# Building the bf16 identity, block-expansion and tie-break constants on GpSimd instead of loading them by DMA

A Trainium2 kernel in raw Bass, reviewed for correctness before it was run.

## The reference

~~~python
import numpy as np
import jax
import jax.numpy as jnp
def _softmax(x, axis=-1):
    return jax.nn.softmax(x, axis=axis)
def _gelu(x):
    return jax.nn.gelu(x, approximate=True)
def _silu(x):
    return jax.nn.silu(x)
def _sigmoid(x):
    return jax.nn.sigmoid(x)
def _layernorm(x, axis=-1, eps=1e-05):
    m = jnp.mean(x, axis=axis, keepdims=True)
    v = jnp.var(x, axis=axis, keepdims=True)
    return (x - m) / jnp.sqrt(v + eps)
def _scatter_add(tgt, idx, src, axis=0):
    return tgt.at[idx].add(src)
def _segment_sum(src, seg, n):
    return jax.ops.segment_sum(src, seg, n)
kernel_name = 'mk_decoder_postln_d1_seqx_r8_509149'
def setup_inputs(seed: int=0):
    np.random.seed(seed)
    _w = jnp.asarray
    def _rec_inputs():
        import jax
        import jax.numpy as jnp
        _rk = jax.random.key(seed)
        x = -0.0003929 + 0.9999 * jax.random.normal(jax.random.fold_in(_rk, 1), (4, 256, 256), jnp.float32)
        _lenS = 256 - jax.random.randint(jax.random.fold_in(_rk, 7), (4,), 0, max(1, 256 // 4) + 1, jnp.int32)
        _lenS2 = 256 - jax.random.randint(jax.random.fold_in(_rk, 8), (4,), 0, max(1, 256 // 4) + 1, jnp.int32)
        _ctx_2048P = jax.random.normal(jax.random.fold_in(_rk, 11), (4, 16, 256), jnp.float32)
        _ctx_2048c = jax.random.dirichlet(jax.random.fold_in(_rk, 511), 0.3 * jnp.ones((16,), jnp.float32), (4, 256))
        _ctx_2048t = jnp.einsum('bsk,bkd->bsd', _ctx_2048c, _ctx_2048P)
        _ctx_2048t = _ctx_2048t * jax.lax.rsqrt(jnp.mean(jnp.square(_ctx_2048t)) + 1e-12) * 0.953939
        ctx_2048 = -0.000514642 + 1.00011 * (_ctx_2048t + 0.3 * jax.random.normal(jax.random.fold_in(_rk, 611), (4, 256, 256), jnp.float32))
        _validS = jnp.arange(256)[None, :] < _lenS[:, None]
        _validS2 = jnp.arange(256)[None, :] < _lenS2[:, None]
        _causal = jnp.tril(jnp.ones((256, 256), dtype=bool))
        mask_BxSxS2_ff0 = jnp.where(jnp.ones((4, 256, 256), dtype=bool), 0.0, -1000000000.0).astype(jnp.float32)
        return (x, ctx_2048, mask_BxSxS2_ff0)
    x, ctx_2048, mask_BxSxS2_ff0 = _rec_inputs()
    def _L0_attn_setup():
        import jax, jax.numpy as jnp
        import numpy as np
        HIDDEN = 256
        N_HEADS = 16
        N_KV_HEADS = 2
        HEAD_DIM = 128
        THETA = 10000.0
        SCALE = 0.08838834764831845
        SOFTCAP = 30.0
        def apply_rotary_emb(x, theta=THETA):
            B, S, H, D = x.shape
            inv_freq = 1.0 / theta ** (jnp.arange(0, D, 2, dtype=jnp.float32) / D)
            t = jnp.arange(S, dtype=jnp.float32)
            freqs = jnp.outer(t, inv_freq)
            cos = jnp.cos(freqs)[None, :, None, :]
            sin = jnp.sin(freqs)[None, :, None, :]
            x1, x2 = (x[..., :D // 2], x[..., D // 2:])
            out = jnp.concatenate([x1 * cos - x2 * sin, x1 * sin + x2 * cos], axis=-1)
            return out.astype(x.dtype)
        key = jax.random.key(seed)
        k1, k2, k3 = jax.random.split(key, 3)
        B, S = (2, 256)
        qkv_out = (N_HEADS + 2 * N_KV_HEADS) * HEAD_DIM
        hidden_states = jax.random.normal(k1, (B, S, HIDDEN), dtype=jnp.float32)
        Wqkv = jax.random.normal(k2, (HIDDEN, qkv_out), dtype=jnp.float32) * HIDDEN ** (-0.5)
        Wo = jax.random.normal(k3, (N_HEADS * HEAD_DIM, HIDDEN), dtype=jnp.float32) * (N_HEADS * HEAD_DIM) ** (-0.5)
        return {'hidden_states': hidden_states, 'Wqkv': Wqkv, 'Wo': Wo}
    _L0_attn_all = _L0_attn_setup()
    _L0_attn_in = {k: v for k, v in _L0_attn_all.items() if k in ('Wqkv', 'Wo')}
    del _L0_attn_all
    def _L0_xattn_setup():
        import jax, jax.numpy as jnp
        import numpy as np
        NUM_HEADS = 16
        EPS = 1e-08
        def _dyn_quant(x):
            s = jnp.maximum(jnp.max(jnp.abs(x), axis=-1, keepdims=True) / 127.0, EPS)
            q = jnp.clip(jnp.round(x / s), -127.0, 127.0)
            return (q, s)
        def _quant_weight(w):
            s = jnp.maximum(jnp.max(jnp.abs(w), axis=1, keepdims=True) / 127.0, EPS)
            q = jnp.clip(jnp.round(w / s), -127.0, 127.0)
            return (q, s)
        def _w8a8_linear(x, w, b):
            qx, sx = _dyn_quant(x)
            qw, sw = _quant_weight(w)
            y = jnp.einsum('bnc,oc->bno', qx, qw) * (sx * sw[:, 0])
            return y + b
        key = jax.random.key(seed)
        ks = jax.random.split(key, 9)
        B, N, L, C = (2, 512, 64, 256)
        sc = 0.02
        return {'x': jax.random.normal(ks[0], (B, N, C), jnp.float32), 'cond': jax.random.normal(ks[1], (B, L, C), jnp.float32), 'mask': jnp.zeros((B, N, L), jnp.float32), 'wq': jax.random.normal(ks[2], (C, C), jnp.float32) * sc, 'bq': jnp.zeros((C,), jnp.float32), 'wk': jax.random.normal(ks[3], (C, C), jnp.float32) * sc, 'bk': jnp.zeros((C,), jnp.float32), 'wv': jax.random.normal(ks[4], (C, C), jnp.float32) * sc, 'bv': jnp.zeros((C,), jnp.float32), 'wo': jax.random.normal(ks[5], (C, C), jnp.float32) * sc, 'bo': jnp.zeros((C,), jnp.float32)}
    _L0_xattn_all = _L0_xattn_setup()
    _L0_xattn_in = {k: v for k, v in _L0_xattn_all.items() if k in ('wq', 'bq', 'wk', 'bk', 'wv', 'bv', 'wo', 'bo')}
    del _L0_xattn_all
    def _L0_ffn_setup():
        import jax, jax.numpy as jnp
        import numpy as np
        N_BLOCKS = 16
        BLOCK_SIZE = 64
        TOP_K = N_BLOCKS // 4
        key = jax.random.key(seed)
        k1, k2, k3, k4, k5 = jax.random.split(key, 5)
        in_f, out_f = (256, 1024)
        x = jax.random.normal(k1, (2, 512, in_f), dtype=jnp.float32)
        Wr = jax.random.normal(k2, (N_BLOCKS, in_f), dtype=jnp.float32) * in_f ** (-0.5)
        br = jnp.zeros((N_BLOCKS,), dtype=jnp.float32)
        W1 = jax.random.normal(k3, (out_f, in_f), dtype=jnp.float32) * in_f ** (-0.5)
        W2 = jax.random.normal(k4, (in_f, out_f), dtype=jnp.float32) * out_f ** (-0.5)
        return {'x': x, 'Wr': Wr, 'br': br, 'W1': W1, 'W2': W2}
    _L0_ffn_all = _L0_ffn_setup()
    _L0_ffn_in = {k: v for k, v in _L0_ffn_all.items() if k in ('Wr', 'br', 'W1', 'W2')}
    del _L0_ffn_all
    return {'x': x, 'ctx_2048': ctx_2048, 'mask_BxSxS2_ff0': mask_BxSxS2_ff0, 'L0_attn_Wqkv': _L0_attn_in['Wqkv'], 'L0_attn_Wo': _L0_attn_in['Wo'], 'L0_xattn_wq': _L0_xattn_in['wq'], 'L0_xattn_bq': _L0_xattn_in['bq'], 'L0_xattn_wk': _L0_xattn_in['wk'], 'L0_xattn_bk': _L0_xattn_in['bk'], 'L0_xattn_wv': _L0_xattn_in['wv'], 'L0_xattn_bv': _L0_xattn_in['bv'], 'L0_xattn_wo': _L0_xattn_in['wo'], 'L0_xattn_bo': _L0_xattn_in['bo'], 'L0_ffn_Wr': _L0_ffn_in['Wr'], 'L0_ffn_br': _L0_ffn_in['br'], 'L0_ffn_W1': _L0_ffn_in['W1'], 'L0_ffn_W2': _L0_ffn_in['W2']}
def reference(x, ctx_2048, mask_BxSxS2_ff0, L0_attn_Wqkv, L0_attn_Wo, L0_xattn_wq, L0_xattn_bq, L0_xattn_wk, L0_xattn_bk, L0_xattn_wv, L0_xattn_bv, L0_xattn_wo, L0_xattn_bo, L0_ffn_Wr, L0_ffn_br, L0_ffn_W1, L0_ffn_W2):
    import jax
    import jax.numpy as jnp
    def _L0_attn_ref(hidden_states, Wqkv, Wo):
        import jax, jax.numpy as jnp
        import numpy as np
        HIDDEN = 256
        N_HEADS = 16
        N_KV_HEADS = 2
        HEAD_DIM = 128
        THETA = 10000.0
        SCALE = 0.08838834764831845
        SOFTCAP = 30.0
        def apply_rotary_emb(x, theta=THETA):
            B, S, H, D = x.shape
            inv_freq = 1.0 / theta ** (jnp.arange(0, D, 2, dtype=jnp.float32) / D)
            t = jnp.arange(S, dtype=jnp.float32)
            freqs = jnp.outer(t, inv_freq)
            cos = jnp.cos(freqs)[None, :, None, :]
            sin = jnp.sin(freqs)[None, :, None, :]
            x1, x2 = (x[..., :D // 2], x[..., D // 2:])
            out = jnp.concatenate([x1 * cos - x2 * sin, x1 * sin + x2 * cos], axis=-1)
            return out.astype(x.dtype)
        B, S, _ = hidden_states.shape
        q_size = N_HEADS * HEAD_DIM
        kv_size = N_KV_HEADS * HEAD_DIM
        qkv = hidden_states @ Wqkv
        xq = qkv[..., :q_size].reshape(B, S, N_HEADS, HEAD_DIM)
        xk = qkv[..., q_size:q_size + kv_size].reshape(B, S, N_KV_HEADS, HEAD_DIM)
        xv = qkv[..., q_size + kv_size:].reshape(B, S, N_KV_HEADS, HEAD_DIM)
        xq = apply_rotary_emb(xq)
        xk = apply_rotary_emb(xk)
        rep = N_HEADS // N_KV_HEADS
        xk = jnp.repeat(xk, rep, axis=2)
        xv = jnp.repeat(xv, rep, axis=2)
        logits = jnp.einsum('bqhd,bkhd->bhqk', xq, xk) * SCALE
        logits = SOFTCAP * jnp.tanh(logits / SOFTCAP)
        causal = jnp.tril(jnp.ones((S, S), dtype=bool))
        logits = jnp.where(causal[None, None], logits, jnp.float32(-1e+30))
        scores = jax.nn.softmax(logits, axis=-1)
        out = jnp.einsum('bhqk,bkhd->bqhd', scores, xv).reshape(B, S, N_HEADS * HEAD_DIM)
        return out @ Wo
    def _L0_xattn_ref(x, cond, mask, wq, bq, wk, bk, wv, bv, wo, bo):
        import jax, jax.numpy as jnp
        import numpy as np
        NUM_HEADS = 16
        EPS = 1e-08
        def _dyn_quant(x):
            s = jnp.maximum(jnp.max(jnp.abs(x), axis=-1, keepdims=True) / 127.0, EPS)
            q = jnp.clip(jnp.round(x / s), -127.0, 127.0)
            return (q, s)
        def _quant_weight(w):
            s = jnp.maximum(jnp.max(jnp.abs(w), axis=1, keepdims=True) / 127.0, EPS)
            q = jnp.clip(jnp.round(w / s), -127.0, 127.0)
            return (q, s)
        def _w8a8_linear(x, w, b):
            qx, sx = _dyn_quant(x)
            qw, sw = _quant_weight(w)
            y = jnp.einsum('bnc,oc->bno', qx, qw) * (sx * sw[:, 0])
            return y + b
        B, N, C = x.shape
        L = cond.shape[1]
        H = NUM_HEADS
        D = C // H
        inv_sqrt_d = np.float32(1.0 / np.sqrt(D))
        q = _w8a8_linear(x, wq, bq).reshape(B, N, H, D).transpose(0, 2, 1, 3)
        k = (cond @ wk.T + bk).reshape(B, L, H, D).transpose(0, 2, 1, 3)
        v = (cond @ wv.T + bv).reshape(B, L, H, D).transpose(0, 2, 1, 3)
        scores = jnp.einsum('bhnd,bhld->bhnl', q, k) * inv_sqrt_d + mask[:, None]
        attn = jax.nn.softmax(scores, axis=-1)
        o = jnp.einsum('bhnl,bhld->bhnd', attn, v)
        o = o.transpose(0, 2, 1, 3).reshape(B, N, C)
        return _w8a8_linear(o, wo, bo)
    def _L0_ffn_ref(x, Wr, br, W1, W2):
        import jax, jax.numpy as jnp
        import numpy as np
        N_BLOCKS = 16
        BLOCK_SIZE = 64
        TOP_K = N_BLOCKS // 4
        x_shape = x.shape
        in_f = x_shape[-1]
        xf = x.reshape(-1, in_f)
        n = xf.shape[0]
        prob = jax.nn.softmax(xf @ Wr.T + br, axis=-1)
        _, idx = jax.lax.top_k(prob, TOP_K)
        mask = jnp.zeros((n, N_BLOCKS), dtype=xf.dtype)
        mask = mask.at[jnp.arange(n)[:, None], idx].set(1.0)
        W1b = W1.reshape(N_BLOCKS, BLOCK_SIZE, in_f)
        h = jnp.einsum('nf,ibf->nib', xf, W1b)
        h = jax.nn.gelu(h, approximate=False) * mask[:, :, None]
        W2b = W2.reshape(in_f, N_BLOCKS, BLOCK_SIZE)
        y = jnp.einsum('nib,fib->nf', h, W2b)
        return y.reshape(x_shape)
    x = _layernorm(x + _L0_attn_ref(x, L0_attn_Wqkv, L0_attn_Wo), axis=-1)
    x = _layernorm(x + _L0_xattn_ref(x, ctx_2048, mask_BxSxS2_ff0, L0_xattn_wq, L0_xattn_bq, L0_xattn_wk, L0_xattn_bk, L0_xattn_wv, L0_xattn_bv, L0_xattn_wo, L0_xattn_bo), axis=-1)
    x = _layernorm(x + _L0_ffn_ref(x, L0_ffn_Wr, L0_ffn_br, L0_ffn_W1, L0_ffn_W2), axis=-1)
    return x
_drawn_inputs = setup_inputs
def setup_inputs(seed=0):
    import zlib
    import numpy as np
    out = dict(_drawn_inputs(seed))
    spreads = {'L0_xattn_bq': (0.0, 0.8),
     'L0_xattn_bk': (0.0, 0.8),
     'L0_xattn_bv': (0.0, 0.1),
     'L0_xattn_bo': (0.0, 0.1),
     'L0_ffn_br': (0.0, 0.1)}
    factors = {'L0_xattn_wq': 8.0, 'L0_xattn_wk': 5.937}
    for name, (base, spread) in spreads.items():
        noise = np.random.default_rng([zlib.crc32(name.encode()), seed]).standard_normal(out[name].shape)
        drawn = base * np.exp(spread * noise) if base else spread * noise
        out[name] = jnp.asarray(drawn.astype(out[name].dtype))
    for name, factor in factors.items():
        out[name] = (out[name] * factor).astype(out[name].dtype)
    return out
~~~

## The kernel before

This version passed the check below.

Parts that the change does not touch are left out, as marked.

~~~python
from contextlib import ExitStack
import ml_dtypes
import numpy as np
import concourse.bass as bass
from concourse import mybir
F32 = mybir.dt.float32
F32R = mybir.dt.float32r
BF16 = mybir.dt.bfloat16
ACT = mybir.ActivationFunctionType
ALU = mybir.AluOpType
AX_X = mybir.AxisListType.X
P = 128
B, T, C = 4, 256, 256
TT = T // P
CK = C // P
NH, NKV, HD = 16, 2, 128
PAIRS = NH // 2
QUADS = NH // 4
SCALE = 0.08838834764831845
SOFTCAP = 30.0
XH, XD = 16, C // 16
XPAIRS = XH // 2
XW = 2 * XD
NBLK, BLK, TOPK = 16, 64, 4
HID = NBLK * BLK
HT = HID // P
EPS_LN, EPS_Q, QMAX = 1e-5, 1e-8, 127.0
ROUND = 12582912.0
NBANK = 7
NEAR = 3
PIECES = 5
PW = (NH + 2 * NKV) * HD // PIECES
def attention_ops(b):
    ops = [("split_x", b, 0), ("rot", b, 0), ("val", b, 0)]
    for s in range(PAIRS + 6):
        if s < PAIRS:
            ops.append(("rot", b, s + 1))
        j = s - 2
        if 0 <= j < PAIRS:
            ops.append(("near", b, j))
            if j % 2:
                ops.append(("far", b, j // 2))
        j = s - 4
# ... lines 44 to 51 left out
def rest_ops(b):
    ops = [("ctx", b, 0), ("ctx", b, 1), ("quant_x", b, 0), *(("turn_k", b, i) for i in range(QUADS)),
           ("turn_x", b, 0), ("query", b, 0), ("turn_q", b, 0)]
    for hp in range(XPAIRS + 1):
        if hp < XPAIRS:
            ops.append(("xscore", b, hp))
        if hp % 2 == 0 and hp + 2 < XPAIRS:
            ops.append(("turn_q", b, hp // 2 + 1))
        if hp >= 1:
# ... lines 61 to 75 left out
def make_plan():
    plan = []
    for op in attention_ops(0):
        kind, _, i = op
        if kind == "rot" and i == 0:
            plan += [("piece", 0, 0), ("piece", 0, 1)]
        if kind == "rot" and i % 2 and i < PAIRS - 1:
            plan.append(("piece", 0, (i + 3) // 2))
        if kind == "proj" and i == 0:
            plan += [("prep", 0, 0), ("prep", 0, 1)]
        plan.append(op)
# ... lines 87 to 89 left out
BANKS = {"rot": 1, "val": 1, "near": 1, "far": 1, "mix": 1, "turn": 1, "ctx": 1, "turn_x": 1, "query": 1,
         "turn_k": 1, "turn_q": 1, "xscore": 2, "turn_p": 1, "xmix": 1, "turn_o": 1, "turn_ox": 1,
         "outproj": 1, "turn_z": 1, "route": 1, "turn_r": 1, "turn_m": 1, "hidden": HT, "ffn": 1,
         "prep": 2}
PER = {"x_hi": 1, "x_lo": 1, "roped": 3 * (PAIRS + 1), "rotated": PAIRS + 1, "values": 1,
       "capped": PAIRS + QUADS, "expd": PAIRS + QUADS, "causal": PAIRS + QUADS, "attn_rec": NH,
       "attn": NH, "attn_T": PAIRS, "projected": PAIRS,
       "ln1": 8, "ln2": 11, "ln3": 8, "rstd1": 1, "rstd2": 1, "rstd3": 1,
       "kv": 8, "quant_y": 7, "quant_o": 7, "y_T": 1, "query": 5, "k_T": QUADS, "q_T": QUADS,
       "xmasked": 5 * XPAIRS, "xexp": 4 * XPAIRS, "probs_T_even": XPAIRS, "probs_T_odd": XPAIRS,
       "xout": QUADS, "xattn": 2 * TT, "o_T": 1, "z_T": 1, "logits": 1, "route": 11, "route_exp": 1,
       "mask_T": 1, "gelu": HT // 2, "masked": HT // 2, "stored": 16}
def build_decoder(nc, x, xT, ctxT, mask, wqkv, wo, wkvT, xwq, xwo, xbias, wrT, br, w1T, w2T,
                  cos, sin, ident, identb, pick, before, out):
    plan = make_plan()
    where = {}
    n_uses = 0
    for kind, b, i in plan:
        for k in range(BANKS.get(kind, 0)):
            where[kind, b, i, k] = n_uses
            n_uses += 1
    used = sorted(where, key=where.get)
    with ExitStack() as ctx:
        def sb(name, shape, dt=F32, parts=P):
            return ctx.enter_context(nc.sbuf_tensor(name, [parts, *shape], dt))
        def sem(name):
            return ctx.enter_context(nc.semaphore(name))
        banks = [ctx.enter_context(nc.psum_tensor(f"bank{i}", [P, 512], F32)) for i in range(NBANK)]
        acc = ctx.enter_context(nc.psum_tensor("acc", [P, TT, C], F32))
# ... lines 119 to 122 left out
        wkv_s = sb("wkv_s", [CK, 2 * C])
        w1_s = sb("w1_s", [CK, HID])
        w2_s = sb("w2_s", [HT, C])
        wr_s = sb("wr_s", [CK, NBLK])
        br_s = sb("br_s", [1], parts=NBLK)
        xw_T = sb("xw_T", [2, CK, C], BF16)
        xw_scale = sb("xw_scale", [2, C])
        bias_s = sb("bias_s", [4, C])
        cos_s, sin_s = sb("cos_s", [T]), sb("sin_s", [T])
        ident_s = sb("ident_s", [P])
        identb_s = sb("identb_s", [P], BF16)
        ones = sb("ones", [P])
        pick_s = sb("pick_s", [HT, P], BF16, parts=NBLK)
        before_s = sb("before_s", [NBLK, NBLK], BF16)
        half = sb("half", [TT])
        xT_s, x_s = sb("xT_s", [CK, T]), sb("x_s", [TT, C])
        x_hi, x_lo = sb("x_hi", [CK, T], F32R), sb("x_lo", [CK, T], F32R)
        rope_t = sb("rope_t", [2, 2, T])
        q_T = sb("q_T", [4, 2, T])
        k_T = sb("k_T", [NKV, T])
        v_s = sb("v_s", [TT, NKV, HD + 1])
        p_near = sb("p_near", [NEAR, 2, T])
        p_far = sb("p_far", [2, 4, P])
        a_rec = sb("a_rec", [2, 2])
        a_s = sb("a_s", [2, TT, 2, HD])
        a_T = sb("a_T", [2, 2, T])
        y1 = sb("y1", [TT, C])
        ctx_s = sb("ctx_s", [CK, T])
        mask_s = sb("mask_s", [TT, T])
        parts = sb("parts", [TT, XH, 4, XD], F32R)
        kS = sb("kS", [QUADS, 2, T], F32R)
        qS = sb("qS", [2, 2, T], F32R)
        xv_s = sb("xv_s", [TT, XH, XW])
        xs = sb("xs", [2, 4, T])
        xmax, xneg = sb("xmax", [2, 4]), sb("xneg", [2, 4])
# ... lines 158 to 165 left out
        z_T = sb("z_T", [CK, T])
        lg_T = sb("lg_T", [T], parts=NBLK)
        r_max, r_sum, r_rec = sb("r_max", [TT]), sb("r_sum", [TT]), sb("r_rec", [TT])
        r_in, prob = sb("r_in", [TT, NBLK]), sb("prob", [TT, NBLK])
        above = sb("above", [TT, NBLK, NBLK], BF16)
        equal = sb("equal", [TT, NBLK, NBLK], BF16)
        rank = sb("rank", [TT, NBLK])
        keep = sb("keep", [TT, NBLK], BF16)
        keep_T = sb("keep_T", [T], BF16, parts=NBLK)
        flat = stage[:].rearrange("p a c n -> p (a c n)")
        g_T = flat[:, 0:HT * T].rearrange("p (t n) -> p t n", t=HT)
        h3, y3 = (flat[:, (HT + CK * n) * T:(HT + CK * (n + 1)) * T].rearrange("p (t c) -> p t c", t=TT)
                  for n in range(2))
        stats = [sb(f"stats{n}", [TT, 6]) for n in (1, 2, 3)]
        moments = [sb(f"moments{n}", [TT, 2]) for n in (1, 2, 3)]
        var_eps = [sb(f"var_eps{n}", [TT]) for n in (1, 2, 3)]
        rstd = [sb(f"rstd{n}", [TT]) for n in (1, 2, 3)]
        sig = {name: sem(name) for name in PER}
        filled = sem("filled")
        x_in, xtok_in, ctx_in, mask_in = sem("x_in"), sem("xtok_in"), sem("ctx_in"), sem("mask_in")
        piece_in = [sem(f"piece_in{i}") for i in range(PIECES)]
        tables_in, wkv_in, xw_in, xbias_in = sem("tables_in"), sem("wkv_in"), sem("xw_in"), sem("xbias_in")
        wo_in, ffn_in, route_in = sem("wo_in"), sem("ffn_in"), sem("route_in")
        piece_hi, piece_lo = sem("piece_hi"), sem("piece_lo")
        ones_set, bias_scaled = sem("ones_set"), sem("bias_scaled")
        quant_w, scale_diag, xw_T_done, xw_scale_done = (sem("quant_w"), sem("scale_diag"),
                                                         sem("xw_T_done"), sem("xw_scale_done"))
        def count(name, b, i=0):
            return b * PER[name] + i + 1
        def wait_for(eng, name, b, i=0):
            if b >= 0:
                eng.wait_ge(sig[name], count(name, b, i))
        def bank(kind, b, i=0, k=0):
            return banks[where[kind, b, i, k] % NBANK]
        def wait_filled(eng, kind, b, i=0, k=0):
            if b >= 0:
                eng.wait_ge(filled, where[kind, b, i, k] + 1)
# ... lines 203 to 223 left out
        def _(sp):
            rows = lambda a: a.rearrange("(k p) n -> p k n", p=P)
            order = [PIECES - 1, *range(PIECES - 1)]
            def load_x(b):
                if b >= 1:
                    wait_for(sp, "x_lo", b - 1)
                sp.dma_start(xT_s[:], rows(xT[b])).then_inc(x_in, 16)
            def load_tokens(b):
                wait_for(sp, "ln1", b - 1, 7)
                sp.dma_start(x_s[:], rows(x[b])).then_inc(xtok_in, 16)
            def load_context(b):
                wait_filled(sp, "ctx", b - 1, 1)
                sp.dma_start(ctx_s[:], rows(ctxT[b])).then_inc(ctx_in, 16)
            def load_mask(b):
                wait_for(sp, "xmasked", b - 1, 5 * XPAIRS - 2)
                sp.dma_start(mask_s[:], rows(mask[b])).then_inc(mask_in, 16)
            load_x(0)
            sp.dma_start(stage[:, 0], rows(wqkv[:, order[0] * PW:(order[0] + 1) * PW])).then_inc(piece_in[0], 16)
            sp.dma_start(cos_s[:], cos).then_inc(tables_in, 16)
            sp.dma_start(sin_s[:], sin).then_inc(tables_in, 16)
            sp.dma_start(ident_s[:], ident).then_inc(tables_in, 16)
            sp.dma_start(identb_s[:], identb).then_inc(tables_in, 16)
            for n, c in enumerate(order[1:], start=1):
                if n >= 3:
                    sp.wait_ge(piece_lo, n - 2)
                sp.dma_start(stage[:, n % 3], rows(wqkv[:, c * PW:(c + 1) * PW])).then_inc(piece_in[n], 16)
            sp.dma_start(wo_s[:], rows(wo)).then_inc(wo_in, 16)
            load_tokens(0)
            for w, a in enumerate((xwq, xwo)):
                sp.dma_start((z, y1)[w][:], rows(a)).then_inc(xw_in, 16)
            sp.dma_start(bias_s[:].rearrange("p a c -> p (a c)"), xbias.partition_broadcast(P)).then_inc(xbias_in, 16)
            sp.dma_start(wkv_s[:], rows(wkvT)).then_inc(wkv_in, 16)
            load_context(0)
            load_mask(0)
            load_x(1)
            sp.dma_start(w1_s[:], rows(w1T)).then_inc(ffn_in, 16)
            sp.dma_start(w2_s[:], rows(w2T)).then_inc(ffn_in, 16)
            sp.dma_start(wr_s[:], rows(wrT)).then_inc(route_in, 16)
            sp.dma_start(br_s[:], br).then_inc(route_in, 16)
            sp.dma_start(pick_s[:], pick).then_inc(route_in, 16)
            sp.dma_start(before_s[:].rearrange("p i j -> p (i j)"), before).then_inc(route_in, 16)
            for b in range(B):
                if b + 1 < B:
                    load_tokens(b + 1)
                    load_context(b + 1)
                    if b + 2 < B:
                        load_x(b + 2)
                    load_mask(b + 1)
                wait_for(sp, "ln3", b, 7)
                sp.dma_start(rows(out[b]), y3).then_inc(sig["stored"], 16)
            sp.wait_ge(sig["stored"], 16 * B)
        @block.tensor
        def _(pe):
# ... lines 277 to 282 left out
            def three_pass(ps, lhs, rhs, k, last):
                for n, (i, j) in enumerate(((0, 0), (0, 1), (1, 0))):
                    ins = mm(ps, lhs[i], rhs[j], start=(k == 0 and n == 0), stop=(last and n == 2))
                return ins
            def rot(b, i):
# ... lines 288 to 290 left out
                for m in range(2):
                    c0 = (NH + m if i == 0 else 2 * i - 2 + m) * HD
                    for k in range(CK):
                        w = [a[:, k, c0:c0 + HD] for a in (wq_hi, wq_lo)]
                        ins = three_pass(ps[:, m * T:(m + 1) * T], w, [x_hi[:, k, :], x_lo[:, k, :]], k, k == CK - 1)
                ins.then_inc(filled, 1)
            def val(b):
                ps = claim("val", b)
                wait_for(pe, "x_lo", b)
                c0 = (NH + NKV) * HD
                for t in range(TT):
                    for k in range(CK):
                        xk = [a[:, k, t * P:(t + 1) * P] for a in (x_hi, x_lo)]
                        w = [a[:, k, c0:c0 + NKV * HD] for a in (wq_hi, wq_lo)]
                        ins = three_pass(ps[:, t * C:(t + 1) * C], xk, w, k, k == CK - 1)
                ins.then_inc(filled, 1)
# ... lines 307 to 313 left out
                wait_for(pe, "rotated", b, 2 * i + 2)
                s = (2 * i) % 4
                mm(ps[:].rearrange("p (h q) -> p h q", h=4), k_T[:, i // 2, P:T],
                   q_T[:, s:s + 2, :, P:T].rearrange("p a h q -> p (a h) q"),
                   start=True, stop=True).then_inc(filled, 1)
            def mix(b, i):
                j, t = divmod(i, 2)
                ps = claim("mix", b, i)
                wait_for(pe, "values", b)
                wait_for(pe, "causal", b, tile_at["near", j])
                if t:
                    wait_for(pe, "causal", b, tile_at["far", j // 2])
                if b == 0 and i == 0:
                    pe.wait_ge(ones_set, 5)
                for m in range(2):
                    o = ps[:, m * (HD + 1):(m + 1) * (HD + 1)]
                    ins = mm(o, p_near[:, j % NEAR, m, t * P:(t + 1) * P], v_s[:, 0, j // 4, :],
                             start=True, stop=(t == 0))
                    if t:
                        ins = mm(o, p_far[:, (j // 2) % 2, 2 * (j % 2) + m, :], v_s[:, 1, j // 4, :],
                                 start=False, stop=True)
                ins.then_inc(filled, 1)
            def turn(b, j):
                ps = claim("turn", b, j)
                wait_for(pe, "attn", b, 2 * j + 1)
                for m in range(2):
# ... lines 340 to 342 left out
            def proj(b, j):
# ... lines 344 to 348 left out
                for t in range(TT):
                    for m in range(2):
                        ins = mm(acc[:, t, :], a_T[:, j % 2, m, t * P:(t + 1) * P], wo_s[:, 2 * j + m, :],
                                 start=(j == 0 and t == 0 and m == 0), stop=(j == PAIRS - 1 and m == 1),
                                 skip_group_check=True)
                ins.then_inc(sig["projected"], 1)
            def prep(i):
                ps = claim("prep", 0, i, 0)[:].bitcast(BF16)
                pe.wait_ge(quant_w, 7 * (i + 1))
                for k in range(CK):
                    for o in range(CK):
                        ins = transpose(ps[:, k * C + o * P:k * C + (o + 1) * P], q_int[:, o, k * P:(k + 1) * P],
                                        identb_s[:])
                ins.then_inc(filled, 1)
                ps = claim("prep", 0, i, 1)
                pe.wait_ge(scale_diag, CK * (i + 1))
                if i == 0:
                    pe.wait_ge(ones_set, 5)
                for o in range(CK):
                    ins = mm(ps[:, o * P:(o + 1) * P], ones[:], q_tmp[:, o, 0:P], start=True, stop=True)
                ins.then_inc(filled, 1)
            def context(b, t):
                ps = claim("ctx", b, t)
                pe.wait_ge(ctx_in, 16 * (b + 1))
                pe.wait_ge(wkv_in, 16)
                for k in range(CK):
                    ins = mm(ps[:, :], ctx_s[:, k, t * P:(t + 1) * P], wkv_s[:, k, :], start=(k == 0), stop=(k == CK - 1))
                ins.then_inc(filled, 1)
            def turn_ints(kind, b, signal):
                ps = claim(kind, b)[:].bitcast(BF16)
                wait_for(pe, signal, b, 6)
                for k in range(CK):
                    for t in range(TT):
                        ins = transpose(ps[:, k * T + t * P:k * T + (t + 1) * P], q_int[:, t, k * P:(k + 1) * P],
                                        identb_s[:])
                ins.then_inc(filled, 1)
            def int_product(kind, b, signal, w):
# ... lines 386 to 426 left out
            def xmix(b, g):
# ... lines 428 to 431 left out
                for k in range(TT):
                    for m in range(4):
                        ins = mm(ps[XW * m:XW * (m + 1), 0:T], xv_s[:, k, 4 * g + m, :], xp_T[:, m // 2, m % 2, k, :],
                                 start=(k == 0), stop=(k == TT - 1))
                ins.then_inc(filled, 1)
# ... lines 437 to 441 left out
                ins.then_inc(filled, 1)
            def turn_z(b):
                ps = claim("turn_z", b)
                wait_for(pe, "ln2", b, 10)
                for k in range(CK):
                    for t in range(TT):
                        ins = transpose(ps[:, k * T + t * P:k * T + (t + 1) * P], z[:, t, k * P:(k + 1) * P], ident_s[:])
                ins.then_inc(filled, 1)
            def route(b):
                ps = claim("route", b)
                wait_for(pe, "z_T", b)
                if b == 0:
                    pe.wait_ge(route_in, 64)
                for k in range(CK):
                    ins = mm(ps[0:NBLK, 0:T], wr_s[:, k, :], z_T[:, k, :], start=(k == 0), stop=(k == CK - 1))
                ins.then_inc(filled, 1)
            def turn_r(b):
                ps = claim("turn_r", b)
                wait_for(pe, "logits", b)
                for t in range(TT):
                    ins = transpose(ps[:, t * NBLK:(t + 1) * NBLK], lg_T[:, t * P:(t + 1) * P],
                                    ident_s[0:NBLK, 0:NBLK])
                ins.then_inc(filled, 1)
            def turn_m(b):
                ps = claim("turn_m", b)[:].bitcast(BF16)
                wait_for(pe, "route", b, 10)
                for t in range(TT):
                    ins = transpose(ps[0:NBLK, t * P:(t + 1) * P], keep[:, t, :], identb_s[:])
                ins.then_inc(filled, 1)
            def hidden(b):
                if b == 0:
                    pe.wait_ge(ffn_in, 32)
                for i in range(HT // 2):
                    ps = claim("hidden", b, 0, 2 * i)
                    for m in range(2):
# ... lines 477 to 481 left out
                    wait_for(pe, "mask_T", b)
                    for m in range(2):
                        ins = mm(ps[:, m * T:(m + 1) * T], pick_s[:, 2 * i + m, :], keep_T[:], start=True, stop=True)
                    ins.then_inc(filled, 1)
            def ffn(b):
                ps = claim("ffn", b)
                wait_for(pe, "masked", b, HT // 2 - 1)
                for t in range(TT):
                    for n in range(HT):
                        ins = mm(ps[:, t * C:(t + 1) * C], g_T[:, n, t * P:(t + 1) * P], w2_s[:, n, :],
                                 start=(n == 0), stop=(n == HT - 1))
                ins.then_inc(filled, 1)
            pe.wait_ge(tables_in, 64)
            for kind, b, i in plan:
                if kind == "rot":
                    rot(b, i)
                elif kind == "val":
                    val(b)
                elif kind == "near":
                    near(b, i)
                elif kind == "far":
                    far(b, i)
                elif kind == "mix":
                    mix(b, i)
                elif kind == "turn":
# ... lines 507 to 544 left out
        def _(act):
# ... lines 546 to 557 left out
            def val(b):
                wait_filled(act, "val", b)
                wait_filled(act, "mix", b - 1, NH - 1)
                copy(v_s[:, :, :, 0:HD], bank("val", b)[:].rearrange("p (t g d) -> p t g d", t=TT, g=NKV))\
                    .then_inc(sig["values"], 1)
            def score(kind, b, i):
# ... lines 564 to 605 left out
            def hidden(b):
                wait_filled(act, "ffn", b - 1)
                for i in range(HT // 2):
                    wait_filled(act, "hidden", b, 0, 2 * i)
                    activation(g_T[:, 2 * i:2 * i + 2, :].rearrange("p t n -> p (t n)"),
                               bank("hidden", b, 0, 2 * i)[:], ACT.Gelu).then_inc(sig["gelu"], 1)
            for kind, b, i in plan:
# ... lines 613 to 641 left out
                elif kind == "turn_z":
                    wait_filled(act, "hidden", b - 1, 0, HT - 1)
                    evacuate(z_T[:].rearrange("p k q -> p (k q)"), bank(kind, b)[:], kind, b, 0, 0, "z_T")
                elif kind == "route":
                    wait_filled(act, kind, b)
                    activation(lg_T[:], bank(kind, b)[0:NBLK, 0:T], ACT.Identity, bias=br_s[:])\
                        .then_inc(sig["logits"], 1)
                elif kind == "turn_r":
                    route_exp(b)
                elif kind == "turn_m":
                    evacuate(keep_T[:], bank(kind, b)[0:NBLK, :].bitcast(BF16)[:, 0:T], kind, b, 0, 0, "mask_T")
                elif kind == "hidden":
                    hidden(b)
        @block.vector
        def _(dve):
            v = nc.vector
            def steps(semaphore, base):
                n = [base]
                def do(ins):
                    ins.then_inc(semaphore, 1)
# ... lines 662 to 693 left out
            def mix(b, i):
# ... lines 695 to 698 left out
                else:
                    wait_filled(dve, "turn", b, j - 2)
                ps = bank("mix", b, i)[:, 0:2 * (HD + 1)].rearrange("p (h d) -> p h d", h=2)
                rec = a_rec[:, i % 2, :].unsqueeze(2)
                v.reciprocal(rec, ps[:, :, HD:HD + 1]).then_inc(sig["attn_rec"], 1)
                wait_for(dve, "attn_rec", b, i)
                v.tensor_tensor(a_s[:, j % 2, t], ps[:, :, 0:HD], rec.to_broadcast([P, 2, HD]), ALU.mult)\
                    .then_inc(sig["attn"], 1)
            def layer_norm(n, b, do, done, h, y):
# ... lines 708 to 713 left out
                done()
                do(v.tensor_scalar(var_eps[n][:], moments[n][:, :, 1], EPS_LN, None, ALU.add))
                dve.wait_ge(sig[f"rstd{n + 1}"], b + 1)
                for t in range(TT):
# ... lines 718 to 726 left out
            def quantise(src, do, done):
# ... lines 728 to 737 left out
                done()
                do(v.tensor_scalar(q_int[:], q_tmp[:], ROUND, None, ALU.subtract))
            def prep(i):
                src = (z, y1)[i]
# ... lines 742 to 747 left out
                for o in range(CK):
                    v.tensor_scalar(q_tmp[:, o, 0:P], ident_s[:], q_scale[:, o:o + 1], None, ALU.mult)\
                        .then_inc(scale_diag, 1)
                factor = XD ** -0.5 if i == 0 else 1.0
                dve.wait_ge(filled, where["prep", 0, i, 1] + 1)
                v.tensor_scalar(xw_scale[:, i, :], bank("prep", 0, i, 1)[:, 0:C], factor, None, ALU.mult)\
                    .then_inc(xw_scale_done, 1)
                if i == 0:
                    dve.wait_ge(xbias_in, 16)
                    v.tensor_scalar(bias_s[:, 0, :], bias_s[:, 0, :], factor, None, ALU.mult).then_inc(bias_scaled, 1)
            def context(b, t):
                do, done = steps(sig["kv"], b * PER["kv"] + 4 * t)
# ... lines 760 to 767 left out
                do(v.tensor_tensor(q_tmp[:, t, :], ps[:, 0:C], bias_s[:, 1, :], ALU.add))
                do(v.tensor_tensor(xv_s[:, t, :, 0:XD], ps[:, C:2 * C].rearrange("p (h c) -> p h c", h=XH),
                                   bias_s[:, 2, :].rearrange("p (h c) -> p h c", h=XH), ALU.add))
                done()
                k = q_tmp[:, t, :].rearrange("p (h c) -> p h c", h=XH).unsqueeze(2).to_broadcast([P, XH, 2, XD])
                do(v.tensor_copy(parts[:, t, :, 0:4:2, :], k))
                done()
# ... lines 775 to 786 left out
            def query(b):
                wait_filled(dve, "query", b)
                if b == 0:
                    dve.wait_ge(xw_scale_done, 2)
                    dve.wait_ge(bias_scaled, 1)
                do, done = steps(sig["query"], b * PER["query"])
                dequantise(bank("query", b), 0, do)
# ... lines 794 to 796 left out
                wait_filled(dve, "turn_k", b, QUADS - 1)
                q = q_tmp[:].rearrange("p t (h c) -> p (t h) c", h=XH).unsqueeze(2).to_broadcast([P, TT * XH, 2, XD])
                qp = parts[:].rearrange("p t h l c -> p (t h) l c")
                do(v.tensor_copy(qp[:, :, 0:2, :], q))
                done()
                do(v.tensor_tensor(qp[:, :, 2:4, :], q, qp[:, :, 0:2, :].bitcast(F32), ALU.subtract))
            def xscore(b, hp):
# ... lines 804 to 818 left out
                done()
                do(v.tensor_scalar(xneg[:, s, :], xmax[:, s, :], -1.0, None, ALU.mult))
            def turn_p(b, h):
                if h % 2:
# ... lines 823 to 827 left out
            def turn_o(b, t):
                wait_filled(dve, "turn_o", b, t)
                ps = bank("turn_o", b, t)[:].rearrange("p (h w) -> p h w", w=XW)
                rec = xrec[:, t, :].unsqueeze(2)
                v.reciprocal(rec, ps[:, :, XD:XD + 1]).then_inc(sig["xattn"], 1)
                wait_for(dve, "xattn", b, 2 * t)
                v.tensor_tensor(q_tmp[:, t, :].rearrange("p (h c) -> p h c", h=XH), ps[:, :, 0:XD],
                                rec.to_broadcast([P, XH, XD]), ALU.mult).then_inc(sig["xattn"], 1)
            def quant_o(b):
                do, done = steps(sig["quant_o"], b * PER["quant_o"])
# ... lines 838 to 851 left out
            def router(b):
                do, done = steps(sig["route"], b * PER["route"])
                wait_filled(dve, "turn_r", b)
                ps = bank("turn_r", b)[:, 0:TT * NBLK].rearrange("p (t n) -> p t n", t=TT)
                wide = lambda a: a[:].unsqueeze(2).to_broadcast([P, TT, NBLK])
                do(v.tensor_reduce(r_max[:], ps, AX_X, ALU.max))
                done()
                do(v.tensor_tensor(r_in[:], ps, wide(r_max), ALU.subtract))
                wait_for(dve, "route_exp", b)
                do(v.tensor_reduce(r_sum[:], prob[:], AX_X, ALU.add))
                done()
                do(v.reciprocal(r_rec[:], r_sum[:]))
                done()
                do(v.tensor_tensor(prob[:], prob[:], wide(r_rec), ALU.mult))
                done()
                other = prob[:].unsqueeze(2).to_broadcast([P, TT, NBLK, NBLK])
                own = prob[:].unsqueeze(3).to_broadcast([P, TT, NBLK, NBLK])
                do(v.tensor_tensor(above[:], other, own, ALU.is_gt))
                do(v.tensor_tensor(equal[:], other, own, ALU.is_equal))
                done()
                if b == 0:
                    dve.wait_ge(route_in, 64)
                do(v.tensor_tensor(equal[:], equal[:], before_s[:].unsqueeze(1).to_broadcast([P, TT, NBLK, NBLK]),
                                   ALU.mult))
                done()
                do(v.tensor_tensor(above[:], above[:], equal[:], ALU.add))
                done()
                do(v.tensor_reduce(rank[:], above[:], AX_X, ALU.add))
                done()
                wait_filled(dve, "turn_m", b - 1)
                do(v.tensor_scalar(keep[:], rank[:], TOPK - 0.5, None, ALU.is_lt))
            def hidden(b):
                for i in range(HT // 2):
                    g = g_T[:, 2 * i:2 * i + 2, :].rearrange("p t n -> p (t n)")
                    wait_for(dve, "gelu", b, i)
                    wait_filled(dve, "hidden", b, 0, 2 * i + 1)
                    v.tensor_tensor(g, g, bank("hidden", b, 0, 2 * i + 1)[:], ALU.mult).then_inc(sig["masked"], 1)
            def ffn(b):
                wait_filled(dve, "ffn", b)
                do, done = steps(sig["ln3"], b * PER["ln3"])
                do(v.tensor_tensor(h3.rearrange("p t c -> p (t c)"), bank("ffn", b)[:],
                                   z[:].rearrange("p t c -> p (t c)"), ALU.add))
                if b:
                    dve.wait_ge(sig["stored"], 16 * b)
                layer_norm(2, b, do, done, h3, y3)
            dve.wait_ge(tables_in, 64)
            for kind, b, i in plan:
                if kind == "split_x":
                    split_x(b)
                elif kind == "piece":
                    split_piece(i)
                elif kind == "rot":
                    rope(b, i)
                elif kind == "mix":
                    mix(b, i)
                elif kind == "norm1":
                    norm1(b)
                elif kind == "prep":
# ... lines 910 to 924 left out
                elif kind == "outproj":
                    outproj(b)
                elif kind == "turn_r":
                    router(b)
                elif kind == "hidden":
                    hidden(b)
                elif kind == "ffn":
                    ffn(b)
        @block.gpsimd
        def _(pool):
            g = nc.gpsimd
            def constants():
                g.memset(ones[:], 1.0).then_inc(ones_set, 1)
                g.memset(half[:], -0.5).then_inc(ones_set, 1)
                g.memset(v_s[:, :, :, HD:HD + 1], 1.0).then_inc(ones_set, 1)
                g.memset(xv_s[:, :, :, XD:XD + 1], 1.0).then_inc(ones_set, 1)
                g.memset(xv_s[:, :, :, XD + 1:XW], 0.0).then_inc(ones_set, 1)
            def rotate(b, i):
                n = b * (PAIRS + 1) + i
                dst = k_T[:] if i == 0 else q_T[:, (i - 1) % 4]
                wait_for(pool, "roped", b, 3 * i + 2)
                g.tensor_tensor(dst, dst, rope_t[:, n % 2], ALU.add).then_inc(sig["rotated"], 1)
            def causal(kind, b, i):
                wait_for(pool, "expd", b, tile_at[kind, i])
                p, heads = (p_near[:, i % NEAR, :, 0:P], 2) if kind == "near" else (p_far[:, i % 2], 4)
                g.affine_select(out=p, in_=p, compare_op=ALU.is_ge, fill=0.0, base=0,
                                pattern=[[0, heads], [1, P]], channel_multiplier=-1).then_inc(sig["causal"], 1)
            def inverse_root(n, b, name, step):
                wait_for(pool, name, b, step)
                g.tensor_tensor(rstd[n][:], var_eps[n][:], half[:], ALU.pow).then_inc(sig[f"rstd{n + 1}"], 1)
            constants()
            pool.wait_ge(ones_set, 5)
            for kind, b, i in plan:
                if kind == "rot":
                    rotate(b, i)
                elif kind in ("near", "far"):
                    causal(kind, b, i)
                elif kind == "norm1":
                    inverse_root(0, b, "ln1", 5)
                elif kind == "outproj":
                    inverse_root(1, b, "ln2", 8)
                elif kind == "ffn":
                    inverse_root(2, b, "ln3", 5)
def rope_tables():
    freq = (np.float32(1.0) / np.float32(10000.0) ** (np.arange(0, HD, 2, dtype=np.float32) / np.float32(HD)))
    angle = np.outer(freq.astype(np.float32), np.arange(T, dtype=np.float32)).astype(np.float32)
    cos, sin = np.cos(angle), np.sin(angle)
    return np.concatenate([cos, cos]), np.concatenate([sin, -sin])
def kernel(**inputs):
    import concourse.bacc as bacc
    from concourse.bass_utils import run_bass_kernel_spmd
    a = {k: np.asarray(v) for k, v in inputs.items()}
    bf16 = ml_dtypes.bfloat16
    cos, sin = rope_tables()
    block_of = np.arange(HID).reshape(HT, P) // BLK
    pick = (block_of[None] == np.arange(NBLK)[:, None, None]).astype(bf16)
    before = np.broadcast_to(np.tril(np.ones((NBLK, NBLK), np.float32), -1).reshape(-1), (P, NBLK * NBLK)).astype(bf16)
    arrays = {
        "x": a["x"],
        "xT": a["x"].transpose(0, 2, 1),
        "ctxT": a["ctx_2048"].transpose(0, 2, 1),
        "mask": a["mask_BxSxS2_ff0"],
        "wqkv": a["L0_attn_Wqkv"],
        "wo": a["L0_attn_Wo"],
        "wkvT": np.concatenate([a["L0_xattn_wk"].T, a["L0_xattn_wv"].T], 1),
        "xwq": a["L0_xattn_wq"],
        "xwo": a["L0_xattn_wo"],
        "xbias": np.concatenate([a[f"L0_xattn_b{n}"] for n in "qkvo"]),
        "wrT": a["L0_ffn_Wr"].T,
        "br": a["L0_ffn_br"].reshape(NBLK, 1),
        "w1T": a["L0_ffn_W1"].T,
        "w2T": a["L0_ffn_W2"].T,
        "cos": cos,
        "sin": sin,
        "ident": np.eye(P, dtype=np.float32),
        "identb": np.eye(P, dtype=np.float32).astype(bf16),
        "pick": pick,
        "before": before,
    }
    arrays = {f"in_{k}": np.ascontiguousarray(v) for k, v in arrays.items()}
    nc = bacc.Bacc("TRN2", target_bir_lowering=False, num_devices=1)
    args = [nc.dram_tensor(k, v.shape, mybir.dt.from_np(v.dtype), kind="ExternalInput").ap() for k, v in arrays.items()]
    out = nc.dram_tensor("out_y", (B, T, C), F32, kind="ExternalOutput").ap()
    build_decoder(nc, *args, out)
    r = run_bass_kernel_spmd(nc, [arrays], core_ids=[0])
    return r.results[0]["out_y"]
~~~

## The change

The kernel stops shipping three constant tables from the host: the bf16 identity, the table that expands the router's kept-block mask to hidden rows, and the strict lower triangle that breaks ties in the top-k. GpSimd fills each buffer with ones and carves the pattern out with `affine_select`, next to the memsets it already did at start-up. One semaphore, `consts_set`, counts all twelve instructions. TensorE and VectorE wait for the full count, and the waits on the shortened DMA groups drop accordingly.

~~~diff
--- before.py
+++ after.py
@@ -1,6 +1,5 @@
 from contextlib import ExitStack
-import ml_dtypes
 import numpy as np
 import concourse.bass as bass
 from concourse import mybir
 F32 = mybir.dt.float32
@@ -27,8 +26,9 @@
 EPS_LN, EPS_Q, QMAX = 1e-5, 1e-8, 127.0
 ROUND = 12582912.0
 NBANK = 7
 NEAR = 3
+CONSTS = 12
 PIECES = 5
 PW = (NH + 2 * NKV) * HD // PIECES
 def attention_ops(b):
     ops = [("split_x", b, 0), ("rot", b, 0), ("val", b, 0)]
@@ -99,9 +99,9 @@
        "xmasked": 5 * XPAIRS, "xexp": 4 * XPAIRS, "probs_T_even": XPAIRS, "probs_T_odd": XPAIRS,
        "xout": QUADS, "xattn": 2 * TT, "o_T": 1, "z_T": 1, "logits": 1, "route": 11, "route_exp": 1,
        "mask_T": 1, "gelu": HT // 2, "masked": HT // 2, "stored": 16}
 def build_decoder(nc, x, xT, ctxT, mask, wqkv, wo, wkvT, xwq, xwo, xbias, wrT, br, w1T, w2T,
-                  cos, sin, ident, identb, pick, before, out):
+                  cos, sin, ident, out):
     plan = make_plan()
     where = {}
     n_uses = 0
     for kind, b, i in plan:
@@ -186,9 +186,9 @@
         piece_in = [sem(f"piece_in{i}") for i in range(PIECES)]
         tables_in, wkv_in, xw_in, xbias_in = sem("tables_in"), sem("wkv_in"), sem("xw_in"), sem("xbias_in")
         wo_in, ffn_in, route_in = sem("wo_in"), sem("ffn_in"), sem("route_in")
         piece_hi, piece_lo = sem("piece_hi"), sem("piece_lo")
-        ones_set, bias_scaled = sem("ones_set"), sem("bias_scaled")
+        consts_set, bias_scaled = sem("consts_set"), sem("bias_scaled")
         quant_w, scale_diag, xw_T_done, xw_scale_done = (sem("quant_w"), sem("scale_diag"),
                                                          sem("xw_T_done"), sem("xw_scale_done"))
         def count(name, b, i=0):
             return b * PER[name] + i + 1
@@ -241,9 +241,8 @@
             sp.dma_start(stage[:, 0], rows(wqkv[:, order[0] * PW:(order[0] + 1) * PW])).then_inc(piece_in[0], 16)
             sp.dma_start(cos_s[:], cos).then_inc(tables_in, 16)
             sp.dma_start(sin_s[:], sin).then_inc(tables_in, 16)
             sp.dma_start(ident_s[:], ident).then_inc(tables_in, 16)
-            sp.dma_start(identb_s[:], identb).then_inc(tables_in, 16)
             for n, c in enumerate(order[1:], start=1):
                 if n >= 3:
                     sp.wait_ge(piece_lo, n - 2)
                 sp.dma_start(stage[:, n % 3], rows(wqkv[:, c * PW:(c + 1) * PW])).then_inc(piece_in[n], 16)
@@ -259,10 +258,8 @@
             sp.dma_start(w1_s[:], rows(w1T)).then_inc(ffn_in, 16)
             sp.dma_start(w2_s[:], rows(w2T)).then_inc(ffn_in, 16)
             sp.dma_start(wr_s[:], rows(wrT)).then_inc(route_in, 16)
             sp.dma_start(br_s[:], br).then_inc(route_in, 16)
-            sp.dma_start(pick_s[:], pick).then_inc(route_in, 16)
-            sp.dma_start(before_s[:].rearrange("p i j -> p (i j)"), before).then_inc(route_in, 16)
             for b in range(B):
                 if b + 1 < B:
                     load_tokens(b + 1)
                     load_context(b + 1)
@@ -322,10 +319,8 @@
                 wait_for(pe, "values", b)
                 wait_for(pe, "causal", b, tile_at["near", j])
                 if t:
                     wait_for(pe, "causal", b, tile_at["far", j // 2])
-                if b == 0 and i == 0:
-                    pe.wait_ge(ones_set, 5)
                 for m in range(2):
                     o = ps[:, m * (HD + 1):(m + 1) * (HD + 1)]
                     ins = mm(o, p_near[:, j % NEAR, m, t * P:(t + 1) * P], v_s[:, 0, j // 4, :],
                              start=True, stop=(t == 0))
@@ -361,10 +356,8 @@
                                         identb_s[:])
                 ins.then_inc(filled, 1)
                 ps = claim("prep", 0, i, 1)
                 pe.wait_ge(scale_diag, CK * (i + 1))
-                if i == 0:
-                    pe.wait_ge(ones_set, 5)
                 for o in range(CK):
                     ins = mm(ps[:, o * P:(o + 1) * P], ones[:], q_tmp[:, o, 0:P], start=True, stop=True)
                 ins.then_inc(filled, 1)
             def context(b, t):
@@ -450,9 +443,9 @@
             def route(b):
                 ps = claim("route", b)
                 wait_for(pe, "z_T", b)
                 if b == 0:
-                    pe.wait_ge(route_in, 64)
+                    pe.wait_ge(route_in, 32)
                 for k in range(CK):
                     ins = mm(ps[0:NBLK, 0:T], wr_s[:, k, :], z_T[:, k, :], start=(k == 0), stop=(k == CK - 1))
                 ins.then_inc(filled, 1)
             def turn_r(b):
@@ -490,9 +483,10 @@
                     for n in range(HT):
                         ins = mm(ps[:, t * C:(t + 1) * C], g_T[:, n, t * P:(t + 1) * P], w2_s[:, n, :],
                                  start=(n == 0), stop=(n == HT - 1))
                 ins.then_inc(filled, 1)
-            pe.wait_ge(tables_in, 64)
+            pe.wait_ge(tables_in, 48)
+            pe.wait_ge(consts_set, CONSTS)
             for kind, b, i in plan:
                 if kind == "rot":
                     rot(b, i)
                 elif kind == "val":
@@ -869,9 +863,9 @@
                 do(v.tensor_tensor(above[:], other, own, ALU.is_gt))
                 do(v.tensor_tensor(equal[:], other, own, ALU.is_equal))
                 done()
                 if b == 0:
-                    dve.wait_ge(route_in, 64)
+                    dve.wait_ge(consts_set, CONSTS)
                 do(v.tensor_tensor(equal[:], equal[:], before_s[:].unsqueeze(1).to_broadcast([P, TT, NBLK, NBLK]),
                                    ALU.mult))
                 done()
                 do(v.tensor_tensor(above[:], above[:], equal[:], ALU.add))
@@ -893,9 +887,9 @@
                                    z[:].rearrange("p t c -> p (t c)"), ALU.add))
                 if b:
                     dve.wait_ge(sig["stored"], 16 * b)
                 layer_norm(2, b, do, done, h3, y3)
-            dve.wait_ge(tables_in, 64)
+            dve.wait_ge(tables_in, 48)
             for kind, b, i in plan:
                 if kind == "split_x":
                     split_x(b)
                 elif kind == "piece":
@@ -933,13 +927,25 @@
         @block.gpsimd
         def _(pool):
             g = nc.gpsimd
             def constants():
-                g.memset(ones[:], 1.0).then_inc(ones_set, 1)
-                g.memset(half[:], -0.5).then_inc(ones_set, 1)
-                g.memset(v_s[:, :, :, HD:HD + 1], 1.0).then_inc(ones_set, 1)
-                g.memset(xv_s[:, :, :, XD:XD + 1], 1.0).then_inc(ones_set, 1)
-                g.memset(xv_s[:, :, :, XD + 1:XW], 0.0).then_inc(ones_set, 1)
+                def select(out, pattern, base, channel, op):
+                    g.affine_select(out=out, in_=out, compare_op=op, fill=0.0, base=base, pattern=pattern,
+                                    channel_multiplier=channel).then_inc(consts_set, 1)
+                g.memset(ones[:], 1.0).then_inc(consts_set, 1)
+                g.memset(half[:], -0.5).then_inc(consts_set, 1)
+                g.memset(v_s[:, :, :, HD:HD + 1], 1.0).then_inc(consts_set, 1)
+                g.memset(xv_s[:, :, :, XD:XD + 1], 1.0).then_inc(consts_set, 1)
+                g.memset(xv_s[:, :, :, XD + 1:XW], 0.0).then_inc(consts_set, 1)
+                g.memset(identb_s[:], 1.0).then_inc(consts_set, 1)
+                g.memset(pick_s[:], 1.0).then_inc(consts_set, 1)
+                g.memset(before_s[:], 1.0).then_inc(consts_set, 1)
+                pool.wait_ge(consts_set, 8)
+                select(identb_s[:], [[-1, P]], 0, 1, ALU.is_equal)
+                select(before_s[:], [[1, NBLK], [-1, NBLK]], 0, 0, ALU.is_gt)
+                select(pick_s[:], [[P, HT], [1, P]], 0, -BLK, ALU.is_ge)
+                pool.wait_ge(consts_set, 11)
+                select(pick_s[:], [[-P, HT], [-1, P]], BLK - 1, BLK, ALU.is_ge)
             def rotate(b, i):
                 n = b * (PAIRS + 1) + i
                 dst = k_T[:] if i == 0 else q_T[:, (i - 1) % 4]
                 wait_for(pool, "roped", b, 3 * i + 2)
@@ -952,9 +958,9 @@
             def inverse_root(n, b, name, step):
                 wait_for(pool, name, b, step)
                 g.tensor_tensor(rstd[n][:], var_eps[n][:], half[:], ALU.pow).then_inc(sig[f"rstd{n + 1}"], 1)
             constants()
-            pool.wait_ge(ones_set, 5)
+            pool.wait_ge(consts_set, CONSTS)
             for kind, b, i in plan:
                 if kind == "rot":
                     rotate(b, i)
                 elif kind in ("near", "far"):
@@ -973,13 +979,9 @@
 def kernel(**inputs):
     import concourse.bacc as bacc
     from concourse.bass_utils import run_bass_kernel_spmd
     a = {k: np.asarray(v) for k, v in inputs.items()}
-    bf16 = ml_dtypes.bfloat16
     cos, sin = rope_tables()
-    block_of = np.arange(HID).reshape(HT, P) // BLK
-    pick = (block_of[None] == np.arange(NBLK)[:, None, None]).astype(bf16)
-    before = np.broadcast_to(np.tril(np.ones((NBLK, NBLK), np.float32), -1).reshape(-1), (P, NBLK * NBLK)).astype(bf16)
     arrays = {
         "x": a["x"],
         "xT": a["x"].transpose(0, 2, 1),
         "ctxT": a["ctx_2048"].transpose(0, 2, 1),
@@ -996,11 +998,8 @@
         "w2T": a["L0_ffn_W2"].T,
         "cos": cos,
         "sin": sin,
         "ident": np.eye(P, dtype=np.float32),
-        "identb": np.eye(P, dtype=np.float32).astype(bf16),
-        "pick": pick,
-        "before": before,
     }
     arrays = {f"in_{k}": np.ascontiguousarray(v) for k, v in arrays.items()}
     nc = bacc.Bacc("TRN2", target_bir_lowering=False, num_devices=1)
     args = [nc.dram_tensor(k, v.shape, mybir.dt.from_np(v.dtype), kind="ExternalInput").ap() for k, v in arrays.items()]
~~~

## The check

The check is the build for the chip, then a run in the instruction-level simulator with its race detector on. The run must end, and the outputs must be finite and agree with the reference within bounds. The ways it can end:

A. it passes
B. a data race: two accesses to the same memory (SBUF, PSUM or DRAM) that nothing orders, a PSUM bank conflict among them
C. a semaphore race: a wait that different increments can meet, or an increment or clear that is not ordered with a wait and can change what the wait sees
D. deadlock or hang: instructions wait on each other for ever, whether the build finds the cycle, the simulator stops, or the run times out
E. NaN or inf turns up in an output or on the way
F. wrong values: finite, but they differ from the reference by more than the check allows
G. a read of memory that was never written or still holds another tile's data, or an access out of bounds
H. the build refuses the kernel: no space, an operand or instruction that the hardware rules do not allow, or a check of the builder such as low-precision accumulation
I. the chip stops the program with an error

## The review, before the run

**Counts on `consts_set`.** `constants()` issues eight memsets: `ones`, `half`, the `v_s` column, two on `xv_s`, `identb_s`, `pick_s` and `before_s`. It then issues three selects and a fourth, so 8 + 3 + 1 = 12, which equals `CONSTS = 12`. Every increment comes from the Pool queue.
- `pool.wait_ge(consts_set, 8)` needs all eight memsets, because no later increment can be issued before it passes.
- `pool.wait_ge(consts_set, 11)` likewise needs every earlier instruction, including the first `pick_s` select. The second in-place select therefore cannot overtake the first.
- TensorE, VectorE and Pool wait for the total of 12, so no other mix of increments can meet a wait.

**Counts on the DMA semaphores.** `tables_in` now has `cos`, `sin` and `ident`, so 3 × 16 = 48. Both `pe.wait_ge(tables_in, 48)` and `dve.wait_ge(tables_in, 48)` match. `route_in` has `wr_s` and `br_s`, so 32, matching `pe.wait_ge(route_in, 32)`. ScalarE's plan loop shows no `tables_in` wait ahead of it. It reads `br_s` after `wait_filled(act, kind, b)` on the route, which TensorE reaches only after `route_in`.

**Who reads the new buffers.**
- `identb_s` is read by TensorE in `prep`, `turn_ints` and `turn_m`. `pick_s` is read by TensorE in `hidden`. Both follow `pe.wait_ge(consts_set, CONSTS)`, placed before the plan loop.
- `before_s` is read by VectorE in `router`, after `dve.wait_ge(consts_set, CONSTS)` at `b == 0`. Later batches follow in the same queue.
- The `ones_set` waits removed from `mix` and `prep` are covered by TensorE's earlier and stronger wait. `half` is read only by Pool, after its own wait for 12.
- No buffer is rewritten after the constants are built, so there is no reuse hazard. The data writes into `v_s` and `xv_s` touch columns disjoint from the memsets, as before.

**Deadlock.** TensorE now blocks at the start on Pool, but `constants()` waits for nothing except Pool's own increments. No cycle is possible.

**Patterns.** The existing `causal` fixes the convention: keep the input where base + channel·partition + Σ step·index satisfies the comparison against zero, otherwise write `fill`.
- Identity: p − j == 0. Correct.
- `before_s[p, i, j]`: i − j > 0. The old table was `np.tril(..., -1)`, which is one for j < i. Same.
- `pick_s[n, t, p]`: the first select keeps 128t + p − 64n ≥ 0, and the second keeps 63 + 64n − 128t − p ≥ 0. Together they give 64n ≤ 128t + p ≤ 64n + 63, which is (128t + p)//64 == n. For n = 3, t = 1, the kept p are 64 to 127, as in the old `block_of`.

**Shapes and initialisation.** `pick_s` has 16 partitions and free dims [8, 128], matching `[[P, HT], [1, P]]`. `before_s` is [16, 16], matching its pattern. A contiguous multi-dimensional operand already goes through `affine_select` in the far case of `causal`. Every element is filled by memset before it is selected. Values 0 and 1 are exact in bf16, so the numerics are unchanged.

**Engine rules.** All operands are in SBUF, so the Trainium skill's PSUM page, which bars GpSimd from PSUM, is respected. The skill's GPSIMD reference warns that consecutive Pool instructions are not a barrier between cores. Each core here rereads only its own partitions, and semaphore waits separate the steps anyway.

**Host side.** The remaining entries of `arrays`, through `ident`, match the new `build_decoder` signature in order. `ml_dtypes` has no use left in `kernel`.

**Least trusted place.** It is the selects with bf16 operands and `ALU.is_equal` or `ALU.is_gt`, since the passing version ran `affine_select` only on fp32 with `is_ge`. A refusal there would be a build failure. Nothing shown forbids it. A second, smaller doubt is a stale use of `ones_set` in a section left out, but each visible consumer was converted.

Chances: A 92%, B 1%, C 1%, D 1%, E 0.5%, F 1%, G 0.5%, H 2.5%, I 0.5%.

Forecast: A

## The result

The version passed the check.

## Why

The three uploaded tables become buffers that GpSimd builds, so the change rests on counts, one in-place chain and three index patterns.

**The count of twelve.** `constants()` issues eight memsets, three selects and one more select, each with `.then_inc(consts_set, 1)`. That makes 12, and `CONSTS = 12`. The waits at 8 and at 11 each equal everything issued so far on the only queue that increments, so they can be met in one way only. A thirteenth expected increment would have left TensorE, VectorE and Pool waiting for ever.

**Memset before select, select before select.** `pool.wait_ge(consts_set, 8)` orders the fills before the selects that rewrite the same bytes. `pool.wait_ge(consts_set, 11)` orders the first pass over `pick_s` before the second. Without the second wait, no semaphore would order two in-place writes of `pick_s`.

**Readers.** `pe.wait_ge(consts_set, CONSTS)` stands before the plan loop. It covers `identb_s`, `pick_s`, `ones` and the constant columns of `v_s` and `xv_s`, so the waits removed from `mix` and `prep` were redundant. `dve.wait_ge(consts_set, CONSTS)` stands directly before the only read of `before_s`. Had TensorE kept a threshold of 5, no wait of its own on `consts_set` would have covered `identb_s`; the order would have rested on an indirect chain, since `mix` waits for `causal`, which Pool signals after its own wait for `CONSTS`, and `prep` follows in TensorE's queue.

**Shortened DMA groups.** `tables_in` has three loads left (48) and `route_in` two (32), and the shown waits read 48 and 32. An old 64 left on either semaphore could never have been met.

**Patterns.** By the convention of `causal`, an element stays where the affine value passes the comparison.
- `identb_s` keeps p − j = 0.
- `before_s` keeps i − j > 0, which equals `np.tril(..., -1)`. With `is_ge` the diagonal would stay, each block would count itself, every rank would rise by one, and `TOPK - 0.5` would keep three blocks instead of four.
- `pick_s` keeps 64n ≤ 128t + p ≤ 64n + 63. A base of `BLK` in place of `BLK - 1` would also admit row 64n + 64, so the first hidden row of the next block would be scaled by the sum of two mask entries.

Zero and one are exact in bf16, so the built tables equal the uploaded ones.

**What the evidence does not settle.** There is one passing run of each version and none with a wait removed, so the effects of the slips above are reasoned and not run. Nothing shows whether the inputs contain exact ties in `prob`. The direction of the tie-break therefore rests on the pattern matching the old table, not on the comparison of outputs. The pass also does not show whether start-up got faster.

## On a chip

The build accepted the bf16 `affine_select` calls with `is_equal` and `is_gt`, but nothing shown establishes how the chip executes them. The Trainium skill's GPSIMD Engine Reference says that program order alone does not hold the Pool cores together; the waits at 8, 11 and 12 in the code already put a semaphore between each dependent step. No chip run is shown.

## The review in hindsight

The forecast was right. The deciding step was the recount: "8 + 3 + 1 = 12, which equals `CONSTS = 12`", together with 48 and 32 for the shortened DMA groups, which closed the hang. The worked bound on `pick_s`, "64n ≤ 128t + p ≤ 64n + 63", closed wrong values by comparing the two selects with the old `block_of` formula.

The review put its least trust in bf16 operands and the new comparison operators, and gave a build refusal its largest chance after a pass. The build and the run show that doubt unfounded for this check.

One point could have been sharper. It showed that `before_s` equals the old table, but did not separate the diagonal from the direction. The diagonal affects every rank, while the direction matters only on an exact tie, so a passing output says little about the latter.

## What to carry to other kernels

When constants move from DMA to on-chip generation, recount both sides: every wait on the DMA group that lost members, and every wait on the semaphore that gained them. Give each in-place step a wait whose count covers the earlier instructions on the same bytes, or an explicit drain. Derive each generated pattern as an inequality and compare it with the host formula it replaces, endpoints included, because a table used only on ties may not be exercised by the output check.
